# A change to a kernel

A Trainium2 kernel in raw Bass. Each change is traced through the code before it is run; then its result is given, and at the end why.

## The inputs

From the reference program:

~~~python
kernel_name = 'mk_decoder_preln_d2_seqx_r4_bd7a96'
~~~

The reference program's inputs, by name, type and shape:

~~~text
x: float32 [16, 256, 256]
ctx_1024: float32 [16, 77, 256]
mask_Bx1xSxS2_ff0: float32 [16, 1, 256, 77]
mask_SxS2_ik0: int32 [256, 77]
L0_attn_Wq: float32 [256, 256]
L0_attn_Wk: float32 [256, 256]
L0_attn_Wv: float32 [256, 256]
L0_attn_Wo: float32 [256, 256]
L0_attn_bo: float32 [256]
L0_xattn_wq: float32 [256, 16, 16]
L0_xattn_wk: float32 [256, 16, 16]
L0_xattn_wv: float32 [256, 16, 16]
L0_xattn_wo: float32 [16, 16, 256]
L0_ffn_gate_w: float32 [16, 256]
L0_ffn_w1: float32 [16, 256, 512]
L0_ffn_w2: float32 [16, 512, 256]
L1_attn_Wq: float32 [512, 256]
L1_attn_Wkv_down: float32 [64, 256]
L1_attn_Wk_up: float32 [512, 64]
L1_attn_Wv_up: float32 [512, 64]
L1_attn_Wo: float32 [256, 512]
L1_xattn_Wq: float32 [256, 256]
L1_xattn_bq: float32 [256]
L1_xattn_Wk: float32 [256, 256]
L1_xattn_bk: float32 [256]
L1_xattn_Wv: float32 [256, 256]
L1_xattn_bv: float32 [256]
L1_xattn_Wo: float32 [256, 256]
L1_xattn_bo: float32 [256]
L1_ffn_w_gate: float32 [768, 256]
L1_ffn_w_up: float32 [768, 256]
L1_ffn_w_down: float32 [256, 768]
~~~

## The kernel

This version passes the check below. Parts that the changes do not touch are left out, as marked.

~~~python
import numpy as np
import concourse.bass as bass
from concourse import mybir
from collections import namedtuple
from contextlib import ExitStack
F32 = mybir.dt.float32
BF16 = mybir.dt.bfloat16
I32 = mybir.dt.int32
U32 = mybir.dt.uint32
I16 = mybir.dt.int16
U16 = mybir.dt.uint16
ALU = mybir.AluOpType
ACT = mybir.ActivationFunctionType
AX = mybir.AxisListType
RMAX = bass.bass_isa.ReduceOp.max
B, S, D = 16, 256, 256
S2 = 77
H, HD = 16, 16
T = 512
NT = T // 128
NB = T // S
NG = B * S // T
# ... lines 23 to 29 left out
FC = FF1 // 128
BLK = 32
# ... lines 32 to 47 left out
    shape = list(ap.shape)
    shape.insert(axis, n)
    return ap.unsqueeze(axis).broadcast_to(shape)
class Norm:
# ... lines 52 to 63 left out
        before = NT * n if before is None else before
# ... lines 65 to 72 left out
    def scale(self, v, q, src, n, tiles=range(NT)):
        v.wait_ge(q.ln_rstd, n + 1)
        for j in tiles:
            v.tensor_scalar(self.h[:, j, :], src[:, j, :], self.mv[:, j, 0:1], self.rstd[:, j:j + 1],
                            ALU.subtract, ALU.mult).then_inc(q.ln_h, 1)
# ... lines 78 to 81 left out
    def tensor(self, p, q, n, banks, ident, before=None):
        before = NT * n if before is None else before
# ... lines 84 to 88 left out
    def scalar(self, a, q, n, banks, hT):
        a.wait_ge(q.hT_psum, n + 1)
        for c in range(2):
            a.activation(hT[:, c, :], banks[c][:, :], ACT.Copy).then_inc(q.hT_ready, 1)
# ... lines 93 to 96 left out
    for base, mult, pattern, op in conditions:
# ... lines 98 to 128 left out
def layer0(nc, ctx, c, io, dr):
    st = ExitStack()
    with st:
        def sb(name, shape, dt=F32):
            return st.enter_context(nc.sbuf_tensor("a_" + name, shape, dt))
        P = c.banks
# ... lines 135 to 147 left out
        before = sb("before", [128, 128], BF16)
# ... lines 149 to 161 left out
        xin, h0 = (early[k].rearrange("p (j d) -> p j d", j=NT) for k in (5, 6))
# ... lines 163 to 177 left out
        at = c.wgT[:, :, :].rearrange("p c n -> p (c n)")[:, 0:NT * D].rearrange("p (j n) -> p j n", j=NT)
# ... lines 179 to 192 left out
        later = c.later
# ... lines 194 to 196 left out
        spare = c.wuT[:, :, :].rearrange("p c n -> p (c n)")
# ... lines 198 to 226 left out
        x_rows = io["x"].rearrange("(i j p) n -> i p j n", p=128, j=NT)
# ... lines 228 to 247 left out
        place, used, front, turn_of = {}, [0, 0, 0, 0], {}, 0
# ... lines 249 to 262 left out
        def room(e, name, i):
# ... lines 264 to 286 left out
        def wait_later_kept(e, name, j):
            kind = [n for n in later_units if (n[:2] == "vo") == (name == "vo")]
            e.wait_ge(q.l_out_kept if name == "vo" else q.l_kept, kind.index(f"{name}{j}") + 1)
        def wait_later_made(e, name, j):
            e.wait_ge(q.l_made, later_units.index(f"{name}{j}") + 1)
# ... lines 292 to 296 left out
        with nc.Block() as block:
            @block.sync
            def _(s):
                def fetch(i):
                    s.dma_start(xin[:, :, :], x_rows[i]).then_inc(q.xin_in, 16)
                def fetch_residual(i):
                    s.dma_start(xr[:, :, :], x_rows[i]).then_inc(q.xr_in, 16)
# ... lines 304 to 366 left out
            def _(g_):
# ... lines 368 to 394 left out
                def one_of_two(i):
# ... lines 396 to 401 left out
                    for m in range(2):
                        for e in range(2):
                            p.tensor_scalar(pkm[i % 2][e][:, m, :], pk[:, m, :], parity[:, e:e + 1], 1.0, ALU.mult, ALU.mult).then_inc(q.km_ready, 1)
# ... lines 405 to 758 left out
            def _(a):
                a.activation(rden[:, 0, 0:1], ident[:, 0:1], ACT.Exp)
                a.wait_ge(q.a_dve, NDVE)
                def keep(name, i, out, src, **how):
                    wait_full(a, name, i)
                    a.activation(out, src, ACT.Copy, **how).then_inc(freed(name, i), 1)
# ... lines 765 to 813 left out
                def normalise(n, i, out, x):
# ... lines 815 to 821 left out
                    for j in range(NT):
                        a.activation(out[:, j, :], x[:, j, :], ACT.Identity, bias=shift[n][:, j:j + 1], scale=rstd[n][:, j:j + 1]).then_inc(h_s[n], 1)
                for t in range(FIRST, LAST):
# ... lines 825 to 887 left out
                    if s == 6:
# ... lines 889 to 896 left out
                        if back4:
                            a.wait_ge(q.top_ready, NT * (g - 3))
                            a.activation(prob[:, :, :], top[:, :, 0:TOPK].rearrange("p j k -> p k j"), ACT.Exp, scale=-1.0).then_inc(q.eneg, 1)
# ... lines 900 to 904 left out
                    for name, j in later_at(t):
# ... lines 906 to 908 left out
                        elif name == "xm":
                            wait_later_made(a, name, j)
                            a.activation(later.scores_row[j], later_bank(name, j)[:, 0:3 * KX], ACT.Copy).then_inc(q.l_kept, 1)
            @block.vector
            def _(v):
# ... lines 914 to 920 left out
                for e in range(2):
                    v.tensor_reduce(parity[:, e:e + 1], headsel[:, :].rearrange("p (r e) -> p e r", e=2)[:, e, :], AX.X, ALU.add).then_inc(q.a_dve, 1)
                def masks(i, w):
# ... lines 924 to 930 left out
                    for rg in range(RG):
                        v.tensor_tensor(A[:, rg, :, :, :].rearrange("p e k t -> p (e k) t"), P[rg][:, :].rearrange("p (n t) -> p n t", t=128),
                                        bcast(causal[:, :], 1, 4), ALU.mult).then_inc(q.front_kept, 1)
                def masked(i, j):
# ... lines 935 to 945 left out
                    v.tensor_reduce(Lm[n % 2][:, :], L[n % 2][:, :, :], AX.X, ALU.max).then_inc(q.Lm_ready, 1)
# ... lines 947 to 949 left out
                def divide(name, i, j, recip, ready, out):
# ... lines 951 to 954 left out
                    v.tensor_tensor(out[:, j, :].rearrange("p (h d) -> p h d", d=HD), o[:, :, 0:HD], bcast(recip[:, j, :], 2, HD),
                                    ALU.mult).then_inc(freed(name, i), 1)
# ... lines 957 to 970 left out
                def shifts(n, i):
                    v.wait_ge(rstd_s[n], i + 1)
                    v.scalar_tensor_tensor(shift[n][:, :], mv[n][:, :, 0], -1.0, rstd[n][:, :], ALU.mult, ALU.mult).then_inc(shift_s[n], 1)
# ... lines 974 to 1121 left out
def share(nc, ctx, c):
    room = ctx.enter_context(nc.sbuf_tensor("shared", [128, 10240], F32))
    c.expert_w = [room[:, 2048 * k:2048 * k + 2048] for k in range(3)]
    c.expert_x = room[:, 6144:10240]
    c.arrived = signals(nc, ctx, "ew0 ew1 ew2 ex0 ex1 ex2 first0 first1 first2 first3 first4")
    c.first = (c.arrived.first0, c.arrived.first1, c.arrived.first2, c.arrived.first3, c.arrived.first4)
    def part(at, shape, dt=F32):
# ... lines 1129 to 1142 left out
    pre["slot"] = [ctx.enter_context(nc.sbuf_tensor(f"slot_{k}", [128, TOPK * NT], I32)) for k in range(2)]
    pre["wt"] = [ctx.enter_context(nc.sbuf_tensor(f"wt_{k}", [128, TOPK * NT], F32)) for k in range(2)]
    for n in ("bq", "bk", "bv"):
        pre[n] = ctx.enter_context(nc.sbuf_tensor("second_" + n, [128, 2], F32))
# ... lines 1147 to 1149 left out
    c.later = namedtuple("Later", "scores_row xm row vo")(
        rows, [r[:, 0:2 * KX].rearrange("p (c b k) -> p c b k", c=2, b=NB) for r in rows],
        [r[:, 2 * KX:3 * KX].rearrange("p (b k) -> p b k", b=NB) for r in rows],
        [c.hT_all[0:S2, 1, T * i:T * i + T].rearrange("p (b n) -> p b n", b=NB) for i in range(NG)])
    c.second_signals = signals(nc, ctx, "c_w slot0_in slot1_in x0_in x1_in c_ctx_in")
def load_expert(s, c, io, e):
    k = e % 3
    done = (c.arrived.ew0, c.arrived.ew1, c.arrived.ew2)[k]
# ... lines 1158 to 1162 left out
def load_slots(s, c, dr, e):
    rows = dr["slots_in"].rearrange("(e j p) d -> e p j d", p=128, j=CAP // 128)[e]
    s.dma_start(slots_of(c, e % 3), rows).then_inc((c.arrived.ex0, c.arrived.ex1, c.arrived.ex2)[e % 3], 16)
# ... lines 1166 to 1184 left out
def fetch_second(s, c, dr, i):
# ... lines 1186 to 1189 left out
    s.dma_start(pre["xin"][k], dr["x_a"].rearrange("(i j p) n -> i p j n", p=128, j=NT)[i]).then_inc(x_in, 16)
# ... lines 1191 to 1195 left out
def experts(nc, ctx, c, io, dr):
    st = ExitStack()
    with st:
        def sb(name, shape, dt=F32):
            return st.enter_context(nc.sbuf_tensor("b_" + name, shape, dt))
        P = c.banks
# ... lines 1202 to 1211 left out
        W = [sb(f"w_rows_{k}", [128, FF1 * D // 128 // BLK, BLK]) for k in range(3)]
        Wi = sb("w_int", [128, FF1 * D // 128 // BLK, BLK], I16)
        wa = sb("w_amax", [128, FF1 * D // 128 // BLK])
        wi = sb("w_inv", [128, FF1 * D // 128 // BLK])
        WT = [w[:, :, :].rearrange("p c n -> p (c n)") for w in (c.wuT, c.wgT, c.wdT)]
        out_rows = dr["slots_out"].rearrange("(e j p) d -> e p j d", p=128, j=RT)
        q = signals(nc, st, "xT_psum xT_ready g_psum g_ready y_psum y_ready b_out0 b_out1 w_in w_steps wt_psum wt_ready")
        w_there = (c.arrived.ew0, c.arrived.ew1, c.arrived.ew2)
        x_there = (c.arrived.ex0, c.arrived.ex1, c.arrived.ex2)
        left = (q.b_out0, q.b_out1)
        NTURN = 2 * FC // 4
        with nc.Block() as block:
            @block.sync
            def _(s):
                for k, (name, r) in enumerate((("L1_ffn_w_up", FC), ("L1_ffn_w_gate", FC), ("L1_ffn_w_down", D // 128))):
                    s.dma_start(W[k][:, :, :].rearrange("p a b -> p (a b)").rearrange("p (r n) -> p r n", r=r),
                                io[name].rearrange("(r p) n -> p r n", p=128)).then_inc(q.w_in, 16)
                for e in range(E):
# ... lines 1230 to 1232 left out
                    if e < E - 1:
                        s.wait_ge(q.y_ready, RT * (e + 1))
# ... lines 1235 to 1245 left out
                for j in range(RT):
                    s.wait_ge(q.y_ready, RT * (E - 1) + j + 1)
# ... lines 1248 to 1251 left out
            def _(p):
                def by_width(e, j):
# ... lines 1254 to 1257 left out
                    elif j == 0:
# ... lines 1259 to 1276 left out
                def rows_out(e, j):
# ... lines 1278 to 1282 left out
                    if n >= 3:
                        p.wait_ge(q.y_ready, n - 2)
                    for f in range(4):
                        t = p.matmul(P[4 + n % 3][:, 0:D], G[e % 2][:, f, 128 * j:128 * j + 128], w2[e % 3][:, f, :], start=(f == 0), stop=(f == 3))
                    t.then_inc(q.y_psum, 1)
                def weight_turned(k, part):
                    w = W[k][:, :, :].rearrange("p a b -> p (a b)")
                    nr = FC if k < 2 else D // 128
                    ncol = 2 * FC // nr
# ... lines 1292 to 1302 left out
                for e in range(E):
                    for n in range(HN):
                        hidden(e, n)
                        if e + 1 < E and n in (1, 3, 4, 5, 6):
                            by_width(e + 1, (1, 3, 4, 5, 6).index(n))
# ... lines 1308 to 1312 left out
            def _(a):
                for e in range(E):
# ... lines 1315 to 1318 left out
                    if 1 <= e <= 3:
                        for m in range(NTURN):
                            a.wait_ge(q.wt_psum, NTURN * (e - 1) + m + 1)
                            a.activation(WT[e - 1][:, 512 * m:512 * m + 512], P[7][:, :], ACT.Copy).then_inc(q.wt_ready, 1)
            @block.vector
            def _(v):
# ... lines 1325 to 1329 left out
                def keep_rows(e, j):
# ... lines 1331 to 1333 left out
                    v.wait_ge(q.y_psum, n + 1)
                    v.tensor_copy(Y[e % 2][:, j, :], P[4 + n % 3][:, 0:D]).then_inc(q.y_ready, 1)
                def quantise_weight(k, n):
                    if n == 0:
                        if k == 0:
                            v.wait_ge(q.w_in, 48)
                        x = v.tensor_reduce(wa[:, :], W[k][:, :, :], AX.X, ALU.max, apply_absolute_value=True)
                    else:
                        v.wait_ge(q.w_steps, 6 * k + n)
                    if n == 1:
                        x = v.tensor_scalar(wa[:, :], wa[:, :], 1.0 / WMAX, 1e-12, ALU.mult, ALU.max)
                    if n == 2:
                        x = v.reciprocal(wi[:, :], wa[:, :])
                    if n == 3:
                        x = v.tensor_tensor(Wi[:, :, :], W[k][:, :, :], bcast(wi[:, :], 2, BLK), ALU.mult)
                    if n == 4:
                        x = v.tensor_scalar(Wi[:, :, :], Wi[:, :, :], WMAX, -WMAX - 1.0, ALU.min, ALU.max)
                    if n == 5:
                        x = v.tensor_tensor(W[k][:, :, :], Wi[:, :, :], bcast(wa[:, :], 2, BLK), ALU.mult)
# ... lines 1353 to 1366 left out
        clear(nc, c.arrived)
def layer1(nc, ctx, c, io, dr):
    st = ExitStack()
    with st:
        def sb(name, shape, dt=F32):
            return st.enter_context(nc.sbuf_tensor("c_" + name, shape, dt))
        P = c.banks
# ... lines 1374 to 1388 left out
        slot, wt, xin = pre["slot"], pre["wt"], pre["xin"]
# ... lines 1390 to 1399 left out
        hT0 = sb("hT0", [128, 2, T])
        hT = sb("hT", [128, 2, T])
        latT = [sb(f"latT_{k}", [128, T]) for k in range(2)]
        lat = [sb(f"lat_{k}", [128, NT, LR]) for k in range(2)]
        qT = [sb(f"qT_{k}", [128, NP, T]) for k in range(2)]
# ... lines 1405 to 1410 left out
        later = c.later
        xm, vo = later.xm, later.vo
# ... lines 1413 to 1419 left out
        xPT = sb("xPT", [S2, T])
# ... lines 1421 to 1447 left out
        turn_of = 0
        for t in range(FIRST, LAST):
            g, s = group_step(t)
            for name, ahead, n in UNITS[s]:
                if there(g + ahead):
                    k = turn_of % 3
# ... lines 1454 to 1456 left out
                    turn_of += 1
        after = {name: n for units in UNITS.values() for name, _, n in units}
        def bank(name, i):
            return P[5 + place[name, i][0]]
        def room(e, name, i):
# ... lines 1462 to 1475 left out
        with nc.Block() as block:
# ... lines 1477 to 1488 left out
            def _(p):
# ... lines 1490 to 1503 left out
                for t in range(FIRST, LAST):
# ... lines 1505 to 1511 left out
                    if there(g):
                        k = t % 2
                        p.wait_ge(q.rsum_ready, t + 1)
                        for e in range(2):
                            for u in range(2):
                                p.tensor_scalar(pr[k][:, e, u, :], pr[k][:, e, u, :], rsum[k][:, e, u:u + 1], 1.0,
                                                ALU.mult, ALU.mult).then_inc(q.pr_ready, 1)
# ... lines 1519 to 1525 left out
            def _(p):
# ... lines 1527 to 1589 left out
                def turn_norm(n, i):
                    for u, half in enumerate("ab"):
                        name = f"turn{n}{half}"
                        room(p, name, i)
# ... lines 1594 to 1597 left out
                def latent(i):
                    wait_kept(p, "turn0a", i)
                    wait_kept(p, "turn0b", i)
                    room(p, "lat", i)
# ... lines 1602 to 1604 left out
                def latent_keys(i):
                    wait_kept(p, "lat", i)
                    room(p, "latk", i)
# ... lines 1608 to 1610 left out
                def queries(i, m):
                    name = f"q{m}"
                    room(p, name, i)
# ... lines 1614 to 1616 left out
                def project(i, b):
                    name = f"project{b}"
                    p.wait_ge(q.aT_ready, NS * i + NP * b + NP)
                    room(p, name, i)
# ... lines 1621 to 1625 left out
                def x_scores(i):
                    wait_kept(p, "turn1a", i)
                    wait_kept(p, "turn1b", i)
                    room(p, "xs", i)
                    for j in range(NT):
                        for u in range(2):
                            x = p.matmul(bank("xs", i)[:, S2 * j:S2 * j + S2], hT[:, u, 128 * j:128 * j + 128], xm[i][:, u, j // 2, :],
                                         start=(u == 0), stop=(u == 1))
                    x.then_inc(full("xs", i), 1)
                def x_turn(i):
                    p.wait_ge(q.xe_ready, NT * (i + 1))
                    room(p, "xturn", i)
# ... lines 1638 to 1640 left out
                def x_values(i, b):
# ... lines 1642 to 1644 left out
                    room(p, name, i)
# ... lines 1646 to 1688 left out
            def _(a):
                a.wait_ge(q.absorb_psum, 2)
                for u in range(2):
                    for e in range(2):
                        a.activation(wa[:, u, :, e, :], P[2 * u + e][:, 0:NP * LR].rearrange("p (m r) -> p m r", m=NP), ACT.Copy,
                                     scale=HD1 ** -0.5).then_inc(q.absorb_kept, 1)
                a.wait_ge(q.absorb_psum, 3)
                for e in range(2):
                    for k in range(2):
                        r = slice(LR * e, LR * e + LR)
                        a.activation(wb[r, 2 * k:2 * k + 2, :].rearrange("p m n -> p (m n)"), P[4 + 2 * e + k][r, :], ACT.Copy).then_inc(q.absorb_kept, 1)
# ... lines 1700 to 1704 left out
                for k in range(NG - NEARLY):
                    a.wait_ge(q.l_made, 2 * (NG - NEARLY) + 2 * k + 1)
                    a.activation(later.scores_row[NEARLY + k], P[2 * k][:, 0:3 * KX], ACT.Copy).then_inc(q.l_kept, 1)
                def keep_unit(name, i, out, src):
                    wait_full(a, name, i)
                    a.activation(out, src, ACT.Copy).then_inc(freed(name, i), 1)
                def keep_norm(n, i, out):
                    for u, half in enumerate("ab"):
# ... lines 1713 to 1721 left out
                def heads(t):
# ... lines 1723 to 1725 left out
                    a.activation(aT[:, m, S * b:S * b + S], P[4][:, 0:S], ACT.Copy).then_inc(q.aT_ready, 1)
                def by_key(t):
# ... lines 1728 to 1730 left out
                    a.activation(PT[t % 2][:, 0, :, :].rearrange("p k t -> p (k t)"), P[2][:, :], ACT.Copy).then_inc(q.PTa_ready, 1)
                def normalise(n, i, x):
# ... lines 1733 to 1737 left out
                    for j in range(NT):
                        a.activation(h[n][:, j, :], x[:, j, :], ACT.Identity, bias=shift[n][:, j:j + 1], scale=rstd[n][:, j:j + 1]).then_inc(h_s[n], 1)
# ... lines 1740 to 1743 left out
                for t in range(FIRST, LAST):
# ... lines 1745 to 1758 left out
                    if s == 4 and late:
                        keep_norm(2, g - 2, [c.hT_all[:, u, T * (g - 2):T * (g - 2) + T] for u in range(2)])
# ... lines 1761 to 1763 left out
                    if s == 6 and behind:
                        keep_norm(1, g - 1, [hT[:, u, :] for u in range(2)])
# ... lines 1766 to 1776 left out
            def _(v):
                v.memset(c.amax[:, :], 0.0).then_inc(q.c_dve, 1)
                v.wait_ge(sq.c_w, 16 * NLOAD)
                v.tensor_scalar(keep[:, :, :], imask[:, :, :], 0.0, HD ** -0.5, ALU.not_equal, ALU.mult).then_inc(q.c_dve, 1)
                v.wait_ge(q.c_dve, 2)
                v.tensor_scalar(pen[:, :, :], keep[:, :, :], HD ** -0.5, 1e9 * HD ** 0.5, ALU.subtract, ALU.mult).then_inc(q.c_dve, 1)
# ... lines 1783 to 1787 left out
                def maxima(t, e):
                    if e == 0:
                        v.wait_ge(q.s_psum, t + 1)
                    v.tensor_reduce(nmax[t % 2][:, e, :], P[e][:, :].rearrange("p (u k) -> p u k", u=2), AX.X, ALU.max,
# ... lines 1792 to 1800 left out
                def mix(i, k):
# ... lines 1802 to 1804 left out
                    for j in range(NT):
                        if k:
                            v.wait_ge(q.mixed, 2 * NT * i + j + 1)
                        v.scalar_tensor_tensor(x3[i % 3][:, j, :], rows[i % 2][:, k, j, :], wt[i % 2][:, NT * k + j:NT * k + j + 1],
                                               x3[i % 3][:, j, :] if k else xin[i % 2][:, j, :], ALU.mult, ALU.add).then_inc(q.mixed, 1)
# ... lines 1810 to 1819 left out
                def shifts(n, i):
                    v.wait_ge(rstd_s[n], i + 1)
                    v.scalar_tensor_tensor(shift[n][:, :], mv[n][:, :, 0], -1.0, rstd[n][:, :], ALU.mult, ALU.mult).then_inc(shift_s[n], 1)
                def normalise(n, i, x):
# ... lines 1824 to 1826 left out
                    for j in range(NT):
                        v.tensor_scalar(h[n][:, j, :], x[:, j, :], mv[n][:, j, 0:1], rstd[n][:, j:j + 1],
                                        ALU.subtract, ALU.mult).then_inc(h_s[n], 1)
# ... lines 1830 to 1835 left out
                def penalties(i):
# ... lines 1837 to 1840 left out
                    for b in range(NB):
                        x = v.tensor_tensor(pen2[:, b, :, :], bcast(later.row[i][:, b, :], 1, NB), keep[:, :, :], ALU.mult)
# ... lines 1843 to 1845 left out
                def masked(i):
                    wait_full(v, "xs", i)
                    v.tensor_tensor(L[:, :, :].rearrange("p (b r) k -> p b r k", b=NB),
                                    bank("xs", i)[:, 0:NT * S2].rearrange("p (b r k) -> p b r k", b=NB, r=2),
                                    bcast(keep[:, :, :], 1, NB), ALU.mult).then_inc(freed("xs", i), 1)
# ... lines 1851 to 1854 left out
                    v.tensor_reduce(xmax[:, :], L[:, :, :], AX.X, ALU.max, negate=True).then_inc(q.xmax_ready, 1)
                def add_context(i):
# ... lines 1857 to 1862 left out
                    for b in range(NB):
                        name = f"xout{b}"
                        wait_full(v, name, i)
                        for j in range(2):
                            x = v.scalar_tensor_tensor(x5[:, 2 * b + j, :], bank(name, i)[:, D * j:D * j + D], xr[:, 2 * b + j:2 * b + j + 1],
                                                       x4[i % 2][:, 2 * b + j, :], ALU.mult, ALU.add)
                            x.then_inc(freed(name, i), 1)
                def largest(i):
                    v.wait_ge(h_s[2], NT * (i + 1))
                    v.tensor_reduce(amax[:, :], h[2][:, :, :].rearrange("p j n -> p (j n)"), AX.X, ALU.max, apply_absolute_value=True).then_inc(q.amax_part, 1)
# ... lines 1873 to 1923 left out
def feed_forward(nc, ctx, c, io, dr, out):
    st = ExitStack()
    with st:
        def sb(name, shape, dt=F32):
            return st.enter_context(nc.sbuf_tensor("d_" + name, shape, dt))
        P = c.banks
        NTOK = B * S
        NU = NG * FC
        NTILE = NU // 2
        W = 2 * T
        wuT, wgT, wdT, hT = c.wuT, c.wgT, c.wdT, c.hT_all
        raw = sb("raw", [128, FC, NTOK])
        NOWN = 13
        up = sb("up", [128, NOWN * W])
        cur = {k: sb("cur_" + k, [128, n]) for k, n in (("g", NU), ("u", NU), ("a", NTILE), ("o", NTILE))}
# ... lines 1939 to 1944 left out
        scale = {k: sb("scale_" + k, [128, 1]) for k in "xguao"}
        inv = {k: sb("inv_" + k, [128, 1]) for k in "xguao"}
        unit = {k: sb("unit_" + k, [128, 1]) for k in "ao"}
        unit_q = {k: sb("unit_q_" + k, [128, 1]) for k in "ao"}
        spare = wgT[:, :, :].rearrange("p c n -> p (c n)")
        sig = spare[:, 0:W]
        sq = [spare[:, W:W + T].bitcast(U16), sb("sig_int", [128, W], U16)[:, :]]
        gi = [sb(f"gate_int_{k}", [128, W], I16)[:, :] for k in range(3)]
        NI = 3
        a_room = gi
        u_room = [sig.bitcast(I16)[:, W * k:W * k + W] for k in range(2)] + [sq[1].bitcast(I16)]
        def pair(ap):
            return ap.rearrange("p (f t) -> p f t", t=T)
# ... lines 1958 to 1963 stand in the diff
            if n == NTILE - 1:
                return pair(wuT[:, :, :].rearrange("p c n -> p (c n)")[:, 0:W])
            i = n - NOWN if n < 19 else NG - 2
            return hT[:, :, T * i:T * i + T]
        def tile(n):
            f = n % (FC // 2)
            g = n // (FC // 2)
# ... lines 1971 to 1995 stand in the diff
                    s.wait_ge(q.y_ready, NT * (NG - 1) + j + 1)
                    s.dma_start(out_rows[NG - 1][:, j, :], xin[NG - 1][:, j, :]).then_inc(q.y_out, 16)
                s.wait_ge(q.y_out, 16 * (NG - 1 + NT))
            @block.gpsimd
            def _(p):
                for n in range(NTILE):
                    p.wait_ge(q.sig_ready, n + 1)
                    if n >= 2:
                        p.wait_ge(q.act_ready, n - 1)
                    p.tensor_scalar(sq[n % 2], sig, 65536.0, 1.0, ALU.mult, ALU.mult).then_inc(q.sq_ready, 1)
            @block.tensor
            def _(p):
                def product(wT, m, bank):
                    g, f = m // FC, m % FC
                    for u in range(2):
                        t = p.matmul(bank[:, :], wT[:, u, 128 * f:128 * f + 128], hT[:, u, T * g:T * g + T], start=(u == 0), stop=(u == 1))
                    t.then_inc(q.unit_made, 1)
                def turn_max(k):
                    n = ORDER.index(k)
# ... lines 2015 to 2017 left out
                def spread_peak(k):
                    n = ORDER.index(k)
# ... lines 2020 to 2023 left out
                for m in range(NU):
                    if m % FC == 0:
                        p.wait_ge(q.xq_ready, m // FC + 1)
# ... lines 2027 to 2029 left out
                for m in range(NU):
# ... lines 2031 to 2033 left out
                        p.wait_ge(q.bank_free, NU + m - (6 if 4 <= m < 11 else 7 if m < NU - 2 else 3))
                    product(wuT, m, unit_bank(m))
                    if m == 1:
                        p.wait_ge(q.bank_free, NU - 3)
                        turn_max("g")
                    if m == 2:
                        spread_peak("g")
                p.wait_ge(q.bank_free, 2 * NU)
                for k in "uao":
                    turn_max(k)
                    spread_peak(k)
# ... lines 2045 to 2055 stand in the diff
                def keep_up(m):
                    n = m // 2
                    if n not in IN_BANKS:
                        a.wait_ge(q.unit_made, 2 * NU if n == NTILE - 1 else NU + m + 1)
                        a.activation(up_tile(n)[:, m % 2, :], unit_bank(m)[:, :], ACT.Copy).then_inc(q.unit_kept, 1)
                def gate_int(n):
                    if n >= 3:
                        a.wait_ge(q.act_ready, n - 2)
                    a.activation(pair(gi[n % 3]), tile(n), ACT.Copy, scale=inv["g"][:, :]).then_inc(q.gi_ready, 1)
                def sigmoid(n):
                    if n:
                        a.wait_ge(q.sq_ready, n)
                    a.wait_ge(q.gi_ready, n + 1)
                    a.activation(sig, gi[n % 3], ACT.Sigmoid, scale=scale["g"][:, :]).then_inc(q.sig_ready, 1)
                for m in range(NU):
                    a.wait_ge(q.unit_made, m + 1)
                    a.activation(raw[:, m % FC, T * (m // FC):T * (m // FC) + T], P[m % 8][:, :], ACT.Copy).then_inc(q.unit_kept, 1)
                a.activation(gi[2][:, 0:1], inv["x"][:, :], ACT.Sigmoid)
# ... lines 2074 to 2076 left out
                gate_int(0)
                keep_up(2)
                sigmoid(0)
                gate_int(1)
                keep_up(3)
                for n in range(1, NTILE):
                    if n + 1 < NTILE:
                        keep_up(2 * n + 2)
                    sigmoid(n)
                    if n + 1 < NTILE:
                        gate_int(n + 1)
# ... lines 2088 to 2111 stand in the diff
                def step(ins):
                    ins.then_inc(q.scale_steps, 1)
                    steps[0] += 1
                    v.wait_ge(q.scale_steps, steps[0])
                def find_peak(k):
                    n = ORDER.index(k)
                    v.wait_ge(q.max_turned, n + 1)
                    v.tensor_reduce(peak[k][:, :], scale_bank[k][0:1, 0:128], AX.X, ALU.max).then_inc(q.peak_made, 1)
                def make_unit(k, factors):
                    step(v.tensor_scalar(unit[k][:, :], factors[0], factors[1], None, ALU.mult))
                    step(v.tensor_scalar(unit_q[k][:, :], unit[k][:, :], 1.0 / QMAX, None, ALU.mult))
                def make_scale(k):
                    n = ORDER.index(k)
                    v.wait_ge(q.peak_spread, n + 1)
                    if k in "ao":
                        step(v.tensor_scalar(scale[k][:, :], gmx[k], unit_q[k][:, :], 1e-12, ALU.mult, ALU.max))
                        step(v.reciprocal(inv[k][:, :], scale[k][:, :]))
                        v.tensor_scalar(inv[k][:, :], inv[k][:, :], unit[k][:, :], None, ALU.mult).then_inc(q.scaled, 1)
                    else:
                        step(v.tensor_scalar(scale[k][:, :], gmx[k], 1.0 / QMAX, 1e-12, ALU.mult, ALU.max))
                        v.reciprocal(inv[k][:, :], scale[k][:, :]).then_inc(q.scaled, 1)
                    v.wait_ge(q.scaled, n + 1)
                def largest(k):
                    v.tensor_reduce(top[k][:, :], cur[k][:, :], AX.X, ALU.max).then_inc(q.max_made, 1)
                def quantise_input(g):
                    cols = hT[:, :, T * g:T * g + T]
                    xi = pair(gi[g % 2])
                    v.tensor_scalar(xi, cols, inv["x"][:, :], None, ALU.mult).then_inc(q.xi_ready, 1)
                    v.wait_ge(q.xi_ready, g + 1)
                    v.tensor_scalar(cols, xi, scale["x"][:, :], None, ALU.mult).then_inc(q.xq_ready, 1)
                def gate_magnitude(m):
                    v.wait_ge(q.unit_kept, m + 1)
                    v.tensor_reduce(cur["g"][:, m:m + 1], P[m % 8][:, :], AX.X, ALU.max, apply_absolute_value=True).then_inc(q.bank_free, 1)
                def up_magnitude(m):
                    if m // 2 in IN_BANKS:
                        v.wait_ge(q.unit_made, NU + m + 1)
                    else:
                        v.wait_ge(q.unit_kept, kept_until(m))
                    v.tensor_reduce(cur["u"][:, m:m + 1], unit_bank(m)[:, :], AX.X, ALU.max, apply_absolute_value=True).then_inc(q.bank_free, 1)
                def activate(n):
                    v.wait_ge(q.gi_ready, n + 1)
                    v.wait_ge(q.sq_ready, n + 1)
                    v.tensor_tensor(tile(n), pair(sq[n % 2]), pair(gi[n % 3]), ALU.mult).then_inc(q.act_ready, 1)
# ... lines 2155 to 2170 stand in the diff
                quantise_input(1)
                for m in range(NU):
                    gate_magnitude(m)
                    if m % FC == 1 and m // FC + 2 < NG:
                        quantise_input(m // FC + 2)
                v.wait_ge(q.bank_free, NU)
                largest("g")
                find_peak("g")
                make_scale("g")
                make_unit("a", (scale["g"][:, :], 1.0 / 65536.0))
                for m in range(4):
                    up_magnitude(m)
                for n in range(NTILE):
                    activate(n)
                    if n + 2 < NTILE:
                        up_magnitude(2 * n + 4)
                    if n + 1 < NTILE:
                        act_magnitude(n)
                    if n + 2 < NTILE:
                        up_magnitude(2 * n + 5)
                v.wait_ge(q.bank_free, 2 * NU)
                largest("u")
                act_magnitude(NTILE - 1)
                find_peak("u")
                v.wait_ge(q.act_part, NTILE)
                largest("a")
# ... lines 2197 to 2230 stand in the diff
def program(nc, io, dr, out):
    ctx = ExitStack()
    with ctx:
        c = Common()
        c.banks = [ctx.enter_context(nc.psum_tensor(f"bank{k}", [128, 512], F32)) for k in range(8)]
        c.scattered = ctx.enter_context(nc.semaphore("scattered"))
        c.gathered = ctx.enter_context(nc.semaphore("gathered"))
        c.ident = ctx.enter_context(nc.sbuf_tensor("ident", [128, 128], F32))
        with ExitStack() as once:
            q = signals(nc, once, "ident_made")
            with nc.Block() as block:
# ... lines 2242 to 2248 left out
        c.wuT = ctx.enter_context(nc.sbuf_tensor("wuT", [128, 2, FF1], F32))
        c.wgT = ctx.enter_context(nc.sbuf_tensor("wgT", [128, 2, FF1], F32))
        c.wdT = ctx.enter_context(nc.sbuf_tensor("wdT", [128, FC, D], F32))
        c.hT_all = ctx.enter_context(nc.sbuf_tensor("hT_all", [128, 2, B * S], F32))
# ... lines 2253 to 2259 left out
def kernel(**inputs):
# ... lines 2261 to 2270 left out
    for k in ("L0_attn_Wq", "L0_attn_Wk", "L0_attn_Wv", "L0_attn_Wo", "L0_ffn_gate_w",
              "L1_attn_Wkv_down", "L1_attn_Wo", "L1_xattn_Wq"):
        lay[k] = t[k].T
# ... lines 2274 to 2278 left out
    for k, v in lay.items():
        arrays[k] = _np.ascontiguousarray(v)
        io[k] = nc.dram_tensor(k, v.shape, _mybir.dt.from_np(v.dtype), kind="ExternalInput").ap()
    f32, i32 = _mybir.dt.float32, _mybir.dt.int32
    dr = {}
    for k, shape, dt in (("x_a", (B * S, D), f32), ("x_c", (B * S, D), f32), ("slots_in", (SLOTS, D), f32),
                         ("slots_out", (SLOTS, D), f32), ("slot_g", (NG, 128, TOPK * NT), i32),
                         ("wt", (NG, 128, TOPK * NT), f32)):
# ... lines 2287 to 2291 left out
~~~

## The check

Each version is built for the chip and then run in the instruction-level simulator with its race detector on. The run must end, and the outputs must be finite and agree with the reference within bounds. A version can fail by a data race, a semaphore race, a deadlock, NaN or inf, wrong values, a read of memory that it has not written, or a refusal by the build. The simulator fills memory that was never written with NaN and refuses most reads of bytes that still belong to an earlier tile. The race detector takes semaphore waits and drains, with what follows from them, as order. Queue order serves between TensorE's matmuls and transposes, except in the row-tile case below; on another engine it does not order a compute instruction's write after an earlier compute instruction's read, whatever the distance. It also counts as data races, when nothing orders them, two engines on one PSUM bank and 32-partition quadrant, reads included; two matmuls from different row tiles of one tiling mode into one bank and quadrant; and two Pool instructions in which different Q7 cores both read or both write the same 16 partitions, the cores being counted from each operand's start partition. A wait on an engine's compute instruction covers its earlier compute instructions. Most reads of SBUF or PSUM bytes last written under another tensor's name are refused, padding included.

## Change 1, to the kernel above

~~~diff
--- before.py
+++ after.py
@@ -1958,6 +1958,8 @@
         IN_BANKS = (19, 20, 22)
         def unit_bank(m):
             return P[m] if m < 4 else P[(m + 1) % 8] if m < NU - 2 else P[m - NU + 5]
+        def pieces(room):
+            return room[:, 0:128 * FC].rearrange("p (f t) -> p f t", t=128)
         def up_tile(n):
             if n < NOWN:
                 return pair(up[:, W * n:W * n + W])
@@ -1971,25 +1973,38 @@
             return raw[:, 2 * f:2 * f + 2, T * g:T * g + T]
         def kept_until(m):
             return NU + sum(k // 2 not in IN_BANKS for k in range(m + 1))
-        of = [pair(up[:, NG * NT * D:NG * NT * D + FC * T]), pair(hT[:, 0, 0:FC * T])]
-        oi = [pair(hT[:, 1, FC * T // 2 * k:FC * T // 2 * k + FC * T // 2].bitcast(I16)) for k in range(2)]
-        xin = [up[:, NT * D * g:NT * D * g + NT * D].rearrange("p (j n) -> p j n", j=NT) for g in range(NG)]
-        PIECES = [(0, 0, 128), (0, 128, 128), (0, 256, 256)] + [(g, 0, T) for g in range(1, NG)]
-        LEAD = 3
+        FT = FC // 2
+        PRODUCT_KEPT = (0, 1, 2) + IN_BANKS
+        IN_TURN = (0, 3, 4, 5, 1, 6, 7, 8, 2, 9, 10, 11, 19, 12, 13, 14, 20, 15, 16, 17, 22, 18, 21, 23)
+        turn_of = {n: r for r, n in enumerate(IN_TURN)}
+        A_ON_DVE = (0, 1, 2, 19, 20, 22)
+        A_ON_POOL = ()
+        def count_a(n, there):
+            return sum((k in there) for k in IN_TURN[:turn_of[n] + 1])
+        later = [n for n in range(FT, NTILE) if n not in IN_BANKS]
+        o_room = [hT[:, k, T * (NG - 1):T * NG].bitcast(I16) for k in range(2)]
+        o_room += [spare[:, W:W + T].bitcast(I16), wuT[:, :, :].rearrange("p c n -> p (c n)")[:, W:W + T].bitcast(I16)]
+        NO = 4
+        unread = hT[:, :, T * (NG - 1):T * NG]
+        X_ROOM = (0, 1, 2, 3, 6, 9, 12, 10)
+        xin = [up[:, W * k:W * k + W].rearrange("p (j n) -> p j n", j=NT) for k in X_ROOM]
         x_rows = dr["x_c"].rearrange("(i j p) n -> i p j n", p=128, j=NT)
         out_rows = out.rearrange("(i j p) n -> i p j n", p=128, j=NT)
         q = signals(nc, st, "max_made max_turned peak_made peak_spread scale_steps scaled xi_ready xq_ready unit_made unit_kept bank_free "
                             "gi_ready sig_ready sq_ready act_ready act_part ui_ready ai_first ai_ready prod_ready prod_part "
-                            "oi_ready of_ready y_psum y_ready y_out "
+                            "ui_again ai_again o_again oi_ready of_ready y_psum y_ready y_out "
                             + " ".join(f"xf_in{g}" for g in range(NG)))
         arrived = (q.xf_in0, q.xf_in1, q.xf_in2, q.xf_in3, q.xf_in4, q.xf_in5, q.xf_in6, q.xf_in7)
         with nc.Block() as block:
             @block.sync
             def _(s):
-                s.wait_ge(q.ui_ready, NG * NT * D // W)
-                for g in range(NG):
+                for g in range(3):
+                    s.wait_ge(q.ui_ready, turn_of[X_ROOM[g]] + 1)
                     s.dma_start(xin[g], x_rows[g]).then_inc(arrived[g], 16)
                 for g in range(NG - 1):
+                    if g + 3 < NG:
+                        s.wait_ge(q.ui_again, later.index(X_ROOM[g + 3]) + 1)
+                        s.dma_start(xin[g + 3], x_rows[g + 3]).then_inc(arrived[g + 3], 16)
                     s.wait_ge(q.y_ready, NT * (g + 1))
                     s.dma_start(out_rows[g], xin[g]).then_inc(q.y_out, 16)
                 for j in range(NT):
@@ -2045,11 +2060,11 @@
                 for g in range(NG):
                     for j in range(NT):
                         n = NT * g + j
-                        p.wait_ge(q.of_ready, g + LEAD if g else min(j, 2) + 1)
+                        p.wait_ge(q.of_ready, NT + FT * g if g else j + 1)
                         if n >= 8:
                             p.wait_ge(q.y_ready, n - 7)
                         for f in range(FC):
-                            t = p.matmul(P[n % 8][:, 0:D], of[g % 2][:, f, 128 * j:128 * j + 128], wdT[:, f, :], start=(f == 0), stop=(f == FC - 1))
+                            t = p.matmul(P[n % 8][:, 0:D], raw[:, f, T * g + 128 * j:T * g + 128 * j + 128], wdT[:, f, :], start=(f == 0), stop=(f == FC - 1))
                         t.then_inc(q.y_psum, 1)
             @block.scalar
             def _(a):
@@ -2088,24 +2103,33 @@
                     if n + 1 < NTILE:
                         keep_up(2 * n + 3)
                 a.wait_ge(q.scaled, 3)
-                for n in range(NTILE):
-                    if n >= NI:
-                        a.wait_ge(q.prod_ready, n - NI + 1)
+                for r, n in enumerate(IN_TURN):
+                    if r >= NI:
+                        a.wait_ge(q.prod_ready, r - NI + 1)
                     if n in IN_BANKS:
                         for m in (2 * n, 2 * n + 1):
-                            x = a.activation(u_room[n % NI][:, T * (m % 2):T * (m % 2) + T], unit_bank(m)[:, :], ACT.Copy, scale=inv["u"][:, :])
+                            x = a.activation(u_room[r % NI][:, T * (m % 2):T * (m % 2) + T], unit_bank(m)[:, :], ACT.Copy, scale=inv["u"][:, :])
                     else:
-                        x = a.activation(pair(u_room[n % NI]), up_tile(n), ACT.Copy, scale=inv["u"][:, :])
+                        x = a.activation(pair(u_room[r % NI]), up_tile(n), ACT.Copy if n in PRODUCT_KEPT else ACT.Abs, scale=inv["u"][:, :])
                     x.then_inc(q.ui_ready, 1)
-                    if n:
-                        if n == 1:
+                    if n not in A_ON_DVE + A_ON_POOL:
+                        if r == 1:
                             a.wait_ge(q.scaled, 4)
-                        a.activation(pair(a_room[n % NI]), tile(n), ACT.Copy, scale=inv["a"][:, :]).then_inc(q.ai_ready, 1)
+                        a.activation(pair(a_room[r % NI]), tile(n), ACT.Copy if n in PRODUCT_KEPT else ACT.Abs,
+                                     scale=inv["a"][:, :]).then_inc(q.ai_ready, 1)
                 a.wait_ge(q.scaled, 5)
-                for n, (g, at, width) in enumerate(PIECES):
-                    if g >= 2:
-                        a.wait_ge(q.of_ready, n - 1)
-                    a.activation(oi[g % 2][:, :, at:at + width], raw[:, :, T * g + at:T * g + at + width], ACT.Copy, scale=inv["o"][:, :]).then_inc(q.oi_ready, 1)
+                for j in range(NT):
+                    a.activation(pieces(o_room[j]), raw[:, :, 128 * j:128 * j + 128], ACT.Copy, scale=inv["o"][:, :]).then_inc(q.oi_ready, 1)
+                for n in range(FT, NTILE):
+                    if n in IN_BANKS:
+                        a.wait_ge(q.of_ready, n + 1 - FT)
+                        a.activation(pair(o_room[(n + 1) % NO]), tile(n), ACT.Copy, scale=inv["o"][:, :]).then_inc(q.oi_ready, 1)
+                    else:
+                        k = later.index(n)
+                        if k >= NI:
+                            a.wait_ge(q.o_again, k - NI + 1)
+                        a.activation(pair(u_room[k % NI]), up_tile(n), ACT.Copy, scale=inv["u"][:, :]).then_inc(q.ui_again, 1)
+                        a.activation(pair(a_room[k % NI]), tile(n), ACT.Copy, scale=inv["a"][:, :]).then_inc(q.ai_again, 1)
             @block.vector
             def _(v):
                 steps = [0]
@@ -2155,16 +2179,30 @@
                 def act_magnitude(n):
                     v.wait_ge(q.act_ready, n + 1)
                     v.tensor_reduce(cur["a"][:, n:n + 1], tile(n), AX.XY, ALU.max, apply_absolute_value=True).then_inc(q.act_part, 1)
+                def a_integers(n):
+                    r = turn_of[n]
+                    if r >= NI:
+                        v.wait_ge(q.prod_ready, r - NI + 1)
+                    v.tensor_scalar(pair(a_room[r % NI]), tile(n), inv["a"][:, :], None, ALU.mult).then_inc(q.ai_first, 1)
                 def product(n):
-                    v.wait_ge(q.ui_ready, n + 1)
-                    if n:
-                        v.wait_ge(q.ai_ready, n)
+                    r = turn_of[n]
+                    v.wait_ge(q.ui_ready, r + 1)
+                    if n in A_ON_DVE:
+                        v.wait_ge(q.ai_first, count_a(n, A_ON_DVE))
+                    elif n in A_ON_POOL:
+                        v.wait_ge(q.ai_pool, count_a(n, A_ON_POOL))
                     else:
-                        v.wait_ge(q.ai_first, 1)
-                    v.tensor_tensor(tile(n), pair(a_room[n % NI]), pair(u_room[n % NI]), ALU.mult).then_inc(q.prod_ready, 1)
+                        v.wait_ge(q.ai_ready, r + 1 - count_a(n, A_ON_DVE + A_ON_POOL))
+                    if n in PRODUCT_KEPT:
+                        v.tensor_tensor(tile(n), pair(a_room[r % NI]), pair(u_room[r % NI]), ALU.mult).then_inc(q.prod_ready, 1)
+                    else:
+                        v.wait_ge(q.prod_ready, r)
+                        v.tensor_tensor_reduce(unread, pair(a_room[r % NI]), pair(u_room[r % NI]), 1.0, 0.0, ALU.mult, ALU.max,
+                                               cur["o"][:, n:n + 1]).then_inc(q.prod_ready, 1)
                 def product_magnitude(n):
-                    v.wait_ge(q.prod_ready, n + 1)
-                    v.tensor_reduce(cur["o"][:, n:n + 1], tile(n), AX.XY, ALU.max, apply_absolute_value=True).then_inc(q.prod_part, 1)
+                    if n in PRODUCT_KEPT:
+                        v.wait_ge(q.prod_ready, turn_of[n] + 1)
+                        v.tensor_reduce(cur["o"][:, n:n + 1], tile(n), AX.XY, ALU.max, apply_absolute_value=True).then_inc(q.prod_part, 1)
                 find_peak("x")
                 make_scale("x")
                 quantise_input(0)
@@ -2197,34 +2235,46 @@
                 make_scale("u")
                 find_peak("a")
                 make_scale("a")
-                v.tensor_scalar(pair(a_room[0]), tile(0), inv["a"][:, :], None, ALU.mult).then_inc(q.ai_first, 1)
-                for n in range(NTILE):
+                a_integers(0)
+                for r, n in enumerate(IN_TURN):
                     product(n)
-                    if n == 0:
+                    if r == 0:
                         make_unit("o", (scale["a"][:, :], scale["u"][:, :]))
-                    if n:
-                        product_magnitude(n - 1)
-                product_magnitude(NTILE - 1)
-                v.wait_ge(q.prod_part, NTILE)
+                    product_magnitude(n)
+                    if r + 2 < NTILE and IN_TURN[r + 2] in A_ON_DVE:
+                        a_integers(IN_TURN[r + 2])
+                v.wait_ge(q.prod_part, len(PRODUCT_KEPT))
+                v.wait_ge(q.prod_ready, NTILE)
                 largest("o")
                 find_peak("o")
                 make_scale("o")
-                def scale_back(n):
-                    g, at, width = PIECES[n]
-                    v.wait_ge(q.oi_ready, n + 1)
-                    if g >= 2:
-                        v.wait_ge(q.y_psum, NT * (g - 1))
-                    v.tensor_scalar(of[g % 2][:, :, at:at + width], oi[g % 2][:, :, at:at + width], scale["o"][:, :], None, ALU.mult).then_inc(q.of_ready, 1)
-                for n in range(LEAD + 1):
-                    scale_back(n)
+                def scale_piece(j):
+                    v.wait_ge(q.oi_ready, j + 1)
+                    v.tensor_scalar(raw[:, :, 128 * j:128 * j + 128], pieces(o_room[j]), scale["o"][:, :], None, ALU.mult).then_inc(q.of_ready, 1)
+                def scale_tile(n):
+                    room = pair(o_room[(n + 1) % NO])
+                    if n in IN_BANKS:
+                        v.wait_ge(q.oi_ready, NT + IN_BANKS.index(n) + 1)
+                    else:
+                        k = later.index(n)
+                        v.wait_ge(q.ui_again, k + 1)
+                        v.wait_ge(q.ai_again, k + 1)
+                        v.wait_ge(q.of_ready, n + 1 - FT)
+                        v.scalar_tensor_tensor(room, pair(a_room[k % NI]), inv["o"][:, :], pair(u_room[k % NI]), ALU.mult, ALU.mult).then_inc(q.o_again, 1)
+                        v.wait_ge(q.o_again, k + 1)
+                    v.tensor_scalar(tile(n), room, scale["o"][:, :], None, ALU.mult).then_inc(q.of_ready, 1)
+                for j in range(NT):
+                    scale_piece(j)
+                for n in range(FT, 2 * FT):
+                    scale_tile(n)
                 for g in range(NG):
                     v.wait_ge(arrived[g], 16)
                     for j in range(NT):
                         n = NT * g + j
                         v.wait_ge(q.y_psum, n + 1)
                         v.tensor_tensor(xin[g][:, j, :], P[n % 8][:, 0:D], xin[g][:, j, :], ALU.add).then_inc(q.y_ready, 1)
-                    if g + 2 < NG:
-                        scale_back(g + LEAD + 1)
+                        if j < FT and g + 2 < NG:
+                            scale_tile(FT * (g + 2) + j)
         clear(nc, q)
 class Common:
     pass
~~~

### Trace

1. Hunks in order.
- Helpers: `pieces(room)` views 768 int16 columns as [128, 6, 128]. The `of`/`oi`/`PIECES` views go; `IN_TURN`, `turn_of`, `PRODUCT_KEPT`, `later`, `o_room`, `unread` and `X_ROOM` come in, with semaphores `ui_again`, `ai_again`, `o_again`.
- Sync: x loads go into chosen tiles of `up`, gated by `ui_ready` or `ui_again`.
- Tensor: down product reads `raw` instead of `of`, waiting on `NT + FT * g`.
- Scalar: tiles run in `IN_TURN` order, some with `ACT.Abs`; a second phase re-quantises `up_tile` and `tile`.
- Vector: `a_integers`, `tensor_tensor_reduce`, a new final sum, `scale_piece`, `scale_tile`.

2. Sizes. `NG` = 16·256/512 = 8. `IN_TURN` has 24 entries, so NTILE = 24, NU = 48, FC = 6, FT = 3, FF1 = 768. W = 1024 and T = 512. `wuT` and `wgT` flatten to 1536 columns, so `[:, W:W + T]` is 1024:1536 and in bounds. Each `o_room` is 512 fp32 columns, or 1024 int16; `pieces` takes 768 of them. `later` is 3..18, 21, 23 (18 tiles). `IN_TURN` holds each of 0..23 once.

3. Does scratch overwrite live data? `up_tile` is `up` for n < 13, `hT` groups 0..5 for 13..18, group 6 for 21, and `wuT[0:1024]` for 23. `unread` and `o_room[0..1]` are `hT` group 7; `o_room[3]` is `wuT` 1024:1536; `o_room[2]` is the old `sq[0]` bytes. All are disjoint from live up tiles. The last matmul reads of `hT` and `wuT`, and the last `sq` reads, precede `v.wait_ge(q.bank_free, 2 * NU)` and the act waits, hence the first product. There is no new allocation, so space does not grow.

4. First-phase slots. At r = 0 (n = 0) DVE makes a into `gi[0]`; ACT makes u into `u_room[0]`. At r = 1 (n = 3) ACT waits `scaled` 4 before using inv a. At r = 3 ACT waits `prod_ready` 1, which is product 0, the last user of slot 0. In general it waits r − 2, covering product r − 3. `a_integers` for r = 4 (n = 1) is issued after product r = 2 and waits `prod_ready` 2, covering product 1 in slot 1. At r = 20 (n = 22) it waits 18, covering r = 17 in slot 2. Both writers are guarded.

5. Do the counts agree? For n = 3, `ai_ready` must reach 2 − 1 = 1, ACT's first. At r = 4, `ai_first` must reach 2. At r = 23 (n = 23), `ai_ready` must reach 24 − 6 = 18, the number of ACT a tiles. The DVE tiles sit at r = 0, 4, 8, 12, 16, 20, and each is issued two turns ahead. `A_ON_POOL` is empty, so the undeclared `q.ai_pool` is never evaluated: `n in A_ON_POOL` is false every time.

6. `tensor_tensor_reduce` takes int16 SBUF inputs with the same start quadrant, an fp32 [128, 2, 512] output and an fp32 [128, 1] accumulator. Is a maximum without absolute value right? The non-kept tiles have `ACT.Abs` on both operands, so products are nonnegative, and seed 0.0 is harmless. The kept tiles keep signs, and `product_magnitude` takes their absolute value. Successive `unread` writes are ordered by `v.wait_ge(q.prod_ready, r)`. `largest("o")` waits for `prod_part` 6 and `prod_ready` 24, all columns. The builder's argument order for this instruction is not in the printed lines and the Trainium skill does not say; residual risk.

7. A kept product writes `tile(n)` in place. Its earlier a reader is `a_integers(n)` on DVE, awaited through `ai_first`. Non-kept tiles leave a in `raw`, which the second phase needs. The kept set 0, 1, 2, 19, 20, 22 exactly covers group 0 and the bank tiles, the ones whose u is not read again.

8. PSUM: bank tiles are read by ACT at r = 12, 16, 20, earlier than before but still after `scaled` 4, which follows the spreading of u and a peaks. The o peak comes after all products. The Trainium skill's PSUM page makes two engines on one bank and quadrant a collision even for reads; `make_scale("o")` and ACT's bank reads are separated by `prod_ready` 24. The first y matmul waits `of_ready` 1, later still. The lines placing the scale banks are left out.

9. Second-phase ACT starts after `scaled` 5, hence after every product. Four pieces go into the four rooms, `oi_ready` 1..4; `scale_piece(j)` waits j + 1, so it writes `raw` columns ACT has finished reading. Tile n = 3 (k = 0): DVE waits `ui_again` 1, `ai_again` 1, and `of_ready` 1 (piece 0 out of room 0), writes room 0, waits `o_again` 1, scales into `tile(3)`. Tile 6 (room 3) waits `of_ready` 4, piece 3. After `scale_tile(n)` the count is n + 2, so a wait of n − 2 means tile n − 4 is out, the previous user of that room. Bank tile 19: ACT waits 17, tile 15, room 0. Tile 23 waits 21, tile 19, room 0. The ACT slots u and a wait `o_again` k − 2, combination k − 3.

10. The bank tiles expect `oi_ready` 5, 6, 7, in ACT's order 19, 20, 22. Does the arithmetic agree? `(a · inv o) · u` versus `(a · u) · inv o` differs only in fp32 rounding before int16; that can flip a value near a half by one step, a small error.

11. Deadlock walk. PE g = 0 needs `of_ready` 1..4; g = 1 needs 7, tiles 3..5, made before the loop; g = 2 needs 10, tiles 6..8, made in DVE's g = 0; g = 7 needs 25, tile 23, made in g = 5. In g = 0, tile 6 needs k = 3 of ACT, which waits `o_again` 1, already met. ACT at 19 needs tile 15, made in g = 3; DVE wants tile 19 only in g = 4. No cycle there.

12. x loads. Rooms 0, 1, 2 wait `ui_ready` 1, 5, 9, each one past its turn; those tiles are not read again. `X_ROOM` 3, 6, 9, 12, 10 wait `ui_again` 1, 4, 7, 10, 8, after the last reads of these tiles. Room 12 is awaited at sync g = 3, where k = 9 needs `o_again` 7, tile 9, made in DVE's g = 1. Room 10 follows at g = 4, before DVE's g = 7. Each load has its own semaphore, in keeping with the skill's DMA page. Store sources and load targets of different groups never share a room, and `y_out` totals still match.

13. PE reads of `raw` meet no later writer: scaled tiles are written once, and writes to other groups are disjoint. Bank reuse keeps `y_ready` n − 7. WAR on `raw` by DVE after its own magnitude reads is covered by `prod_part` and the act-phase waits.

14. Weighing: every traced wait covers its hazard. The riskiest access is the room rotation in `scale_tile`, closed by `v.wait_ge(q.of_ready, n + 1 - FT)`; the x loads over `up` are closed by `ui_ready` or `ui_again`. What remains is the unverified call form of `tensor_tensor_reduce`, a build matter. The forecast is that the version passes.

Verdict before the run: it passes the check (chance of passing: 82 in 100).

### Result

The version passed the check. It also gave the right result on a Trainium2 chip.

## Why change 1 passed

A near version failed with a data race:

~~~text
RaceCondition: Single-core race (core 0)
WRITE(hT_all) without proper synchronization with prior op WRITE(hT_all) which is DVE instruction #2100, but this WRITE is only synchronized with DVE instructions through #2098.
Prior Instruction I-17783 : DVE TENSOR_TENSOR_REDUCE_MULT_MAX wait:S[ai_ready]>=1 out=[dt.float32@hT_all_set+3584:[[8192, 128], [4096, 2], [1, 512]], dt.float32@d_cur_o_set+3:[[24, 128], [1, 1]]] in=[dt.int16@d_gate_int_1_set:[[1024, 128], [1, 1024]], dt.int16@wgT_set+1024:[[3072, 128], [1, 1024]], 0, 1] isa_opcode=174 verify=True op_name=TENSOR_TENSOR_REDUCE_MULT_MAX rd1_en=True subdim=0 shape=CustomDveShape.TTSS imm2=0.0 row=1 perf_max=0 stateful=False 
[cut]
~~~

From that version to this one:

~~~diff
--- before.py
+++ after.py
@@ -2197,4 +2197,5 @@
                         v.tensor_tensor(tile(n), pair(a_room[r % NI]), pair(u_room[r % NI]), ALU.mult).then_inc(q.prod_ready, 1)
                     else:
+                        v.wait_ge(q.prod_ready, r)
                         v.tensor_tensor_reduce(unread, pair(a_room[r % NI]), pair(u_room[r % NI]), 1.0, 0.0, ALU.mult, ALU.max,
                                                cur["o"][:, n:n + 1]).then_inc(q.prod_ready, 1)
@@ -2259,4 +2260,5 @@
                         v.wait_ge(q.ui_again, k + 1)
                         v.wait_ge(q.ai_again, k + 1)
+                        v.wait_ge(q.of_ready, n + 1 - FT)
                         v.scalar_tensor_tensor(room, pair(a_room[k % NI]), inv["o"][:, :], pair(u_room[k % NI]), ALU.mult, ALU.mult).then_inc(q.o_again, 1)
                         v.wait_ge(q.o_again, k + 1)
~~~

The easiest break is the scratch output `unread`. Eighteen of the 24 turns run `v.tensor_tensor_reduce(unread, ...)`, all writing the same bytes of `hT_all` group 7, on one engine. By the check's stated rule, order comes from semaphore waits and drains, with what follows from them, and queue order serves between TensorE's matmuls and transposes, except in the row-tile case, but not between these VectorE writes. `v.wait_ge(q.prod_ready, r)` therefore orders each write: turn 2 waits for 2, which covers turn 1's product.

The near version lacked that line. Its message names the prior write, DVE instruction #2100, output `hT_all_set+3584` (7·512) and `d_cur_o_set+3`: tile 3, turn 1. The other write is cut off, but it is likely turn 2's product of tile 4. Without the line that product waits only for `ui_ready` 3 and `ai_ready` 2, which ACT increments, so the detector sees order only through #2098. The printed code never reads `unread` for its value, so this pair by itself should corrupt nothing; the near version on a chip: not run.

The line `v.wait_ge(q.of_ready, n + 1 - FT)` also differs. It stops a combination from overwriting a room that DVE may still be reading. The printed message does not show that hazard.

Other risks close too: `ACT.Abs` makes an unsigned maximum right for tiles not kept, and the turn counts agree.

The trace in hindsight. Step 6 decided it: it named successive `unread` writes and the `prod_ready` wait that orders them. Step 14 ranked the room rotation above it, while the near run's message points to `unread`.

Step 5 is false in "each is issued two turns ahead": `a_integers(0)` is issued before the loop, so only the other five DVE tiles (1, 2, 19, 20, 22) are. Step 1 is false in "a new final sum": the diff leaves the `v.tensor_tensor(xin[g][:, j, :], ...)` add unchanged, and only the rooms behind `xin` and the scale calls around it differ.

The remaining counts recompute correctly, among them `ai_ready` 18, `of_ready` 25 and `o_again` 7.

Step 6's doubt about the call form of `tensor_tensor_reduce` is settled: it built and gave right results. Step 10's rounding concern stayed within bounds. Step 8 left the scale banks open because their lines are left out; the simulator and the chip run passed.

To carry over. When a change makes many VectorE instructions write one scratch output, check that a semaphore wait or an explicit drain covers the previous write before each, even if the scratch is never read, because the check does not count VectorE queue order.
